# A change to a kernel

A Trainium2 kernel in raw Bass. Each change is traced through the code before it is run; then its result is given, and at the end why.

## The inputs

The reference program's inputs, by name, type and shape:

~~~text
dense_ctx: float32 [1024, 16]
ids: int32 [1024, 32]
tbl_0: float32 [1250, 64]
tbl_1: float32 [12500, 64]
tbl_2: float32 [12500, 64]
tbl_3: float32 [125000, 64]
tbl_4: float32 [125000, 64]
tbl_5: float32 [12500, 64]
tbl_6: float32 [125000, 64]
tbl_7: float32 [1250, 64]
tbl_8: float32 [1000, 64]
tbl_9: float32 [12500, 64]
tbl_10: float32 [1000, 64]
tbl_11: float32 [12500, 64]
tbl_12: float32 [1250, 64]
tbl_13: float32 [1000, 64]
tbl_14: float32 [12500, 64]
tbl_15: float32 [1250, 64]
tbl_16: float32 [1000, 64]
tbl_17: float32 [12500, 64]
tbl_18: float32 [1000, 64]
tbl_19: float32 [1250, 64]
tbl_20: float32 [1250, 64]
tbl_21: float32 [1000, 64]
tbl_22: float32 [1000, 64]
tbl_23: float32 [12500, 64]
tbl_24: float32 [1000, 64]
tbl_25: float32 [1250, 64]
tbl_26: float32 [1250, 64]
tbl_27: float32 [1250, 64]
tbl_28: float32 [1000, 64]
tbl_29: float32 [1000, 64]
tbl_30: float32 [1000, 64]
tbl_31: float32 [1000, 64]
W_top1: float32 [208, 512]
b_top1: float32 [512]
W_top2: float32 [512, 256]
b_top2: float32 [256]
W_top3: float32 [256, 1]
L0_rec_W1: float32 [128, 1024]
L0_rec_b1: float32 [128]
L0_rec_W2: float32 [128, 2048]
L0_rec_b2: float32 [128]
~~~

## The kernel

This version passes the check below. Lines that stand in the diff are not repeated here, as marked.

~~~python
import concourse.bass as bass
from concourse import mybir
from contextlib import ExitStack
B = 1024
F = 32
D = 64
O = 128
H = 64
DENSE = 16
HID1, HID2 = 512, 256
M1, M2 = HID1 // 128, HID2 // 128
P = 128
CB = 8
N = CB * D
CHUNKS = B // CB
PAIRS = CHUNKS // 2
BT = B // P
GS = P // F
PAIR_GATHERS = 2 * CB // GS
ROW = B * D + 1024
SH = P // F
HALF = F // 2
REM = 2 * HALF
# ... lines 24 to 30 stand in the diff
    i32 = mybir.dt.int32
    ALU = mybir.AluOpType
    ACT = mybir.ActivationFunctionType
    ctx = ExitStack()
    with ctx:
        def sb(name, shape, dt=fp32):
            return ctx.enter_context(nc.sbuf_tensor(name, shape, dt))
        def ps(name, shape):
            return ctx.enter_context(nc.psum_tensor(name, shape, fp32))
        def sem(name):
            return ctx.enter_context(nc.semaphore(name))
        emb = nc.dram_tensor("emb_rows", [2 * F, ROW], fp32, kind="Internal")
        ids_n = sb("ids_n", [PAIRS, GS, PAIR_GATHERS, F], i32)
# ... lines 44 to 71 stand in the diff
        wt1a = sb("wt1a", [P, HID1])
        wt1b = sb("wt1b", [P, HID1])
        wt2 = sb("wt2", [P, HID1 // P, HID2])
        wt3 = sb("wt3", [P, HID2 // P])
        bt1 = sb("bt1", [P, HID1 // P])
        bt2 = sb("bt2", [P, HID2 // P])
# ... lines 78 to 87 stand in the diff
        w2staged = pfar[:, 0, :, :]
        w1staged = pfar[:, 1, 0, :]
        hid1 = [pnear[:, 0, :, :], pnear[:, 1, :, :]]
        hid2 = [prod1[:, 2 * h:2 * h + 2, :] for h in range(2)]
        w1_in = sem("w1_in")
        w2_in = sem("w2_in")
        small_in = sem("small_in")
        top_in = sem("top_in")
        ids_in = sem("ids_in")
        ids_float = sem("ids_float")
        ids_turned = sem("ids_turned")
# ... lines 99 to 105 stand in the diff
        ident_ready = sem("ident_ready")
        w1_step = sem("w1_step")
        w1_staged = sem("w1_staged")
        w1_second = sem("w1_second")
        w2_wide = sem("w2_wide")
# ... lines 111 to 128 stand in the diff
        z1_ready = sem("z1_ready")
        z2_ready = sem("z2_ready")
        dense_placed = sem("dense_placed")
        top_mm = sem("top_mm")
        top_ready = sem("top_ready")
# ... lines 134 to 139 stand in the diff
        TOP_DMAS = 7
        def diagonals(wide, shift, row0=0):
            base = wide[:, 64 * row0 + shift:64 * row0 + shift + 1]
            return bass.AP(base.tensor, base.offset, [list(base.ap[0]), [SH, K1], [65, F], [1, SH]])
        def in_tiles(staged):
            return staged.rearrange("o (k i q) -> o k i q", k=K1, i=F)
        def columns(staged):
            return [staged[:, k * P:(k + 1) * P] for k in range(K1)]
        def flat(t):
            return t.rearrange("p k o -> p (k o)")
        W1_TURN = (columns(w1staged), P)
        REM_TURN = (w1rem, 3 * REM)
        FAR_TURNS = [(columns(w2staged[:, h, :]), P) for h in range(A2)]
        NEAR_TURNS = [(columns(w2staged[:, A2 + h, :]), P) for h in range(A2)]
# ... lines 154 to 166 stand in the diff
            nc.gpsimd.memset(ident[:, :], 0.0).then_inc(ident_zero, 1)
            pool.wait_ge(ident_zero, 1)
            nc.gpsimd.affine_select(out=ident[:, :], in_=ident[:, :], compare_op=ALU.not_equal, fill=1.0,
                                    base=0, pattern=[[-1, P]], channel_multiplier=1).then_inc(ident_ready, 1)
# ... lines 171 to 190 stand in the diff
                         ).then_inc(ids_in, 16)
            sp.dma_start(table_row[:, :], a["table_rows"]).then_inc(ids_in, 16)
            sp.dma_start(w1n, a["L0_rec_W1"]).then_inc(w1_in, 16)
            sp.dma_start(w2n, a["L0_rec_W2"]).then_inc(w2_in, 16)
# ... lines 195 to 205 stand in the diff
                    sp.dma_start(far[s][:, k, :], src).then_inc(far_in[s], 16)
            def load_rem(col):
# ... lines 208 to 228 stand in the diff
            sp.dma_start(wt1b[:, :], a["W_top1"][O - H:2 * O - H, :]).then_inc(top_in, 16)
            sp.dma_start(wt2[:, :, :], a["W_top2"].rearrange("(k p) n -> p k n", p=P)).then_inc(top_in, 16)
            with nc.allow_non_contiguous_dma(reason="short columns of biases"):
# ... lines 232 to 253 stand in the diff
            sp.wait_ge(y_stored, 16)
        @block.vector
        def _(dve):
            dve.wait_ge(ids_in, 32)
            nc.vector.tensor_copy(ids_f[:, :, :].rearrange("r g (f q) -> r g f q", q=GS),
                                  ids_n[:, :, :, :].rearrange("r q g f -> r g f q")).then_inc(ids_float, 1)
            dve.wait_ge(ids_turned, 1)
            nc.vector.tensor_scalar(idx_all[:, :, :], tp[0][:, 0:PAIR_GATHERS * PAIRS].rearrange(
                "p (g r) -> p g r", g=PAIR_GATHERS), table_row[:, :], None, ALU.add).then_inc(idx_all_ready, 1)
            dve.wait_ge(w1_in, 16)
            w1im = w1n.rearrange("o (i m) -> o i m", i=F)
            w1mi = w1n.rearrange("o (m i) -> o i m", i=F)
            wide1 = w1wide.rearrange("o (i m) -> o i m", m=2 * F)
            nc.vector.tensor_tensor(wide1[:, :, 0:F], w1im, w1mi, ALU.add)
            nc.vector.tensor_tensor(wide1[:, :, F:2 * F], w1im, w1mi, ALU.add)
            for u in range(2):
                last = nc.vector.memset(w1rem[u], 0.0)
            last.then_inc(w1_step, 1)
            dve.wait_ge(w1_step, 1)
            nc.vector.tensor_copy(w1wide[:, 0:65 * (F - 1) + 1:65], w1n[:, 0:(F + 1) * (F - 1) + 1:F + 1]).then_inc(w1_step, 1)
            w16 = w1wide[:, HALF:HALF + 65 * (HALF - 1) + 1:65]
            nc.vector.tensor_copy(w16hi[:, :], w16).then_inc(w1_step, 1)
            dve.wait_ge(w1_step, 3)
            nc.vector.tensor_copy(in_tiles(w1staged), diagonals(w1wide, 0)).then_inc(w1_staged, 1)
            for u in range(2):
                hi0, lo1, hi2 = (w1rem[u][:, b * REM + u:(b + 1) * REM:2] for b in range(3))
                nc.vector.tensor_copy(hi0, w16hi[:, :].bitcast(fp32))
                nc.vector.tensor_tensor(lo1, w16, w16hi[:, :].bitcast(fp32), ALU.subtract)
                last = nc.vector.tensor_copy(hi2, w16hi[:, :].bitcast(fp32))
            last.then_inc(w1_second, 1)
            dve.wait_ge(w2_in, 16)
            wide2 = w2wide.rearrange("o (h m) -> o h m", m=2 * F)
            nc.vector.tensor_copy(wide2[:, :, 0:F], w2n.rearrange("o (h m) -> o h m", m=F)).then_inc(w2_wide, 1)
            dve.wait_ge(w2_wide, 1)
            dve.wait_ge(w2_second, 1)
            for h in range(A2):
                last = nc.vector.tensor_copy(in_tiles(w2staged[:, h, :]), diagonals(w2wide, SH * K1, F * h))
            last.then_inc(far_staged, 1)
            dve.wait_ge(tp_filled, 1)
# ... lines 293 to 348 stand in the diff
            pe.wait_ge(ident_ready, 1)
            pe.wait_ge(ids_float, 1)
            for g in range(PAIR_GATHERS):
                mm = nc.tensor.transpose(tp[0][:, g * PAIRS:(g + 1) * PAIRS], ids_f[:, g, :],
                                         ident[0:PAIRS, 0:PAIRS])
            mm.then_inc(ids_turned, 1)
            pe.wait_ge(idx_all_ready, 1)
            def turn(n, sources, rows):
                if n >= 2:
                    pe.wait_ge(tp_copied, n - 1)
                for k, src in enumerate(sources):
                    mm = nc.tensor.transpose(tp[n % 2][0:rows, k * P:(k + 1) * P], src, ident[:, :])
                mm.then_inc(tp_filled, 1)
            pe.wait_ge(w1_staged, 1)
            turn(0, *W1_TURN)
# ... lines 364 to 374 stand in the diff
            def layer1(s):
                for k in range(K1):
# ... lines 377 to 406 stand in the diff
            pe.wait_ge(z1_ready, CHUNKS)
            for h in range(2):
                cols = slice(h * N, (h + 1) * N)
                pe.wait_ge(z2_ready, (h + 1) * CHUNKS // 2)
                for m in range(M1):
                    n, mc = h * M1 + m, slice(m * P, (m + 1) * P)
                    if n >= len(top_acc):
                        pe.wait_ge(top_ready, n - len(top_acc) + 1)
                    acc = top_acc[n % len(top_acc)]
                    nc.tensor.matmul(acc[:, :], wt1a[:, mc], z1[:, cols], start=True, stop=False)
                    nc.tensor.matmul(acc[:, :], wt1b[:, mc], z2[:, cols], start=False, stop=True).then_inc(top_mm, 1)
            for h in range(2):
                for m in range(M2):
                    n = 2 * M1 + h * M2 + m
                    pe.wait_ge(top_ready, max((h + 1) * M1, n - len(top_acc) + 1))
                    for k in range(M1):
                        mm = nc.tensor.matmul(top_acc[n % len(top_acc)][:, :], wt2[:, k, m * P:(m + 1) * P],
                                              hid1[h][:, k, :], start=(k == 0), stop=(k == M1 - 1))
                    mm.then_inc(top_mm, 1)
            for h in range(2):
                pe.wait_ge(top_ready, 2 * M1 + (h + 1) * M2)
                for k in range(M2):
                    mm = nc.tensor.matmul(acc2[h][0:1, :], wt3[:, k:k + 1], hid2[h][:, k, :],
                                          start=(k == 0), stop=(k == M2 - 1))
                mm.then_inc(y_mm, 1)
        @block.scalar
        def _(act):
            def relu_sums(acc, bias, rows, z, c, ready):
                for b in range(CB):
                    cols = slice(b * D, (b + 1) * D)
                    ins = nc.scalar.activation(acc[rows, cols], acc[rows, cols], ACT.Relu, bias=bias[rows, :],
# ... lines 438 to 444 stand in the diff
                act.wait_ge(acc2_ready, c + 1)
                relu_sums(acc2[s], bias2, slice(0, P), z2, c, z2_ready)
            def remainder_hi(pair):
                act.wait_ge(rem_prod_ready, pair + 1)
                nc.scalar.copy(rem_parts[0:REM, :], rem_prod[:, :])
                nc.scalar.copy(rem_parts[REM:2 * REM, :], rem_prod[:, :]).then_inc(rem_hi_ready, 1)
            act.wait_ge(ident_ready, 1)
            nc.scalar.activation(y[0:1, 0:1], ident[0:1, 0:1], ACT.Relu)
            act.wait_ge(w2_in, 16)
            nc.scalar.copy(w2wide.rearrange("o (h m) -> o h m", m=2 * F)[:, :, F:2 * F],
                           w2n.rearrange("o (h m) -> o h m", m=F)).then_inc(w2_second, 1)
            act.wait_ge(w2_second, 1)
            act.wait_ge(w2_wide, 1)
            for h in range(A2):
                last = nc.scalar.copy(in_tiles(w2staged[:, A2 + h, :]), diagonals(w2wide, 0, F * h))
            last.then_inc(near_staged, 1)
            remainder_hi(0)
            act.wait_ge(small_in, 16 * SMALL_DMAS)
# ... lines 463 to 481 stand in the diff
            for layer, (ms, bias, hid) in enumerate(((M1, bt1, hid1), (M2, bt2, hid2))):
                for h in range(2):
                    for m in range(ms):
                        n = layer * 2 * M1 + h * ms + m
                        act.wait_ge(top_mm, n + 1)
                        nc.scalar.activation(hid[h][:, m, :], top_acc[n % len(top_acc)][:, :], ACT.Relu,
                                             bias=bias[:, m:m + 1]).then_inc(top_ready, 1)
            for h in range(2):
                act.wait_ge(y_mm, h + 1)
                nc.scalar.copy(y[0:1, h * N:(h + 1) * N], acc2[h][0:1, :]).then_inc(y_ready, 1)
def kernel(**inputs):
    import numpy as _np
    import concourse.bacc as _bacc
    from concourse import mybir as _mybir
    from concourse.bass_utils import run_bass_kernel_spmd as _run
    nc = _bacc.Bacc("TRN2", target_bir_lowering=False, num_devices=1)
    tables = [_np.asarray(inputs.pop(f"tbl_{f}")) for f in range(F)]
    first_row = _np.cumsum([0] + [t.shape[0] for t in tables[:-1]])
    inputs["tables"] = _np.concatenate(tables, axis=0)
    inputs["table_rows"] = _np.repeat(first_row.astype(_np.float32), GS)[:, None]
    arrays, aps = {}, {}
    for name, value in inputs.items():
        v = _np.ascontiguousarray(value)
        arrays[f"in_{name}"] = v
        aps[name] = nc.dram_tensor(f"in_{name}", v.shape, _mybir.dt.from_np(v.dtype), kind="ExternalInput").ap()
    aps["out"] = nc.dram_tensor("out_y", (B, 1), _mybir.dt.float32, kind="ExternalOutput").ap()
    build_dlrm(nc, aps)
    r = _run(nc, [arrays], core_ids=[0])
    return r.results[0]["out_y"]
~~~

## The check

Each version is built for the chip and then run in the instruction-level simulator with its race detector on. The run must end, and the outputs must be finite and agree with the reference within bounds. A version can fail by a data race, a semaphore race, a deadlock, NaN or inf, wrong values, a read of memory that it has not written, or a refusal by the build. The simulator fills memory that was never written with NaN and refuses most reads of bytes that still belong to an earlier tile. The race detector takes semaphore waits and drains, with what follows from them, as order. Queue order serves between TensorE's matmuls and transposes, except in the row-tile case below; on another engine it does not order a compute instruction's write after an earlier compute instruction's read, whatever the distance. It also counts as data races, when nothing orders them, two engines on one PSUM bank and 32-partition quadrant, reads included; two matmuls from different row tiles of one tiling mode into one bank and quadrant; and two Pool instructions in which different Q7 cores both read or both write the same 16 partitions, the cores being counted from each operand's start partition. A wait on an engine's compute instruction covers its earlier compute instructions. Most reads of SBUF or PSUM bytes last written under another tensor's name are refused, padding included.

## Change 1, to the kernel above

~~~diff
--- before.py
+++ after.py
@@ -24,7 +24,9 @@
 K1 = HALF // SH
 K2 = F // SH - K1
 A2 = H // F
-T = A2 * K1
+T_NEAR = A2 * K1
+T_SPLIT = T_NEAR + K2
+U = 6
 def build_dlrm(nc, a):
     fp32 = mybir.dt.float32
     fp32r = mybir.dt.float32r
@@ -44,28 +46,31 @@
         ids_f = sb("ids_f", [PAIRS, PAIR_GATHERS, F * GS])
         table_row = sb("table_row", [P, 1])
         idx_all = sb("idx_all", [P, PAIR_GATHERS, PAIRS], i32)
-        idx = sb("idx", [P, PAIR_GATHERS], i32)
-        gathered = sb("gathered", [P, PAIR_GATHERS, D])
+        idx = [sb(f"idx_{s}", [P, PAIR_GATHERS], i32) for s in range(3)]
+        gathered = [sb(f"gathered_{s}", [P, PAIR_GATHERS, D]) for s in range(3)]
         ident = sb("ident", [P, P])
         bias1 = sb("bias1", [P, 1])
         bias2 = sb("bias2", [P, 1])
         w1T = sb("w1T", [P, K1, O])
         w1remT = sb("w1remT", [3 * REM, 2, O], fp32r)
-        w2T = sb("w2T", [P, T, O])
-        w2nearT = sb("w2nearT", [P, T, O])
+        w2T = sb("w2T", [P, K2, O])
+        w2hi = sb("w2hi", [P, T_SPLIT, O], fp32r)
+        w2lo = sb("w2lo", [P, T_SPLIT, O], fp32r)
         w16hi = sb("w16hi", [P, HALF], fp32r)
         h0 = [sb(f"h0_{s}", [P, N]) for s in range(2)]
-        near = [sb(f"near_{s}", [P, K1, N]) for s in range(2)]
+        near = [sb(f"near_{s}", [P, K1, N]) for s in range(3)]
         far = [sb(f"far_{s}", [P, K2, N]) for s in range(2)]
         rem_a = sb("rem_a", [REM, N])
         rem_b = sb("rem_b", [REM, N])
         rem_prod = sb("rem_prod", [REM, N])
         rem_parts = sb("rem_parts", [3 * REM, N], fp32r)
         prod1 = sb("prod1", [P, K1, N])
-        x1 = [sb(f"x1_{s}", [H, N]) for s in range(2)]
-        x1rep = [sb(f"x1rep_{s}", [P, A2, N]) for s in range(2)]
+        x1 = sb("x1", [H, N])
+        x1rep = sb("x1rep", [P, A2, N])
         pnear = sb("pnear", [P, A2, K1, N])
         pfar = sb("pfar", [P, A2, K2, N])
+        phi = sb("phi", [P, T_SPLIT, N], fp32r)
+        plo = sb("plo", [P, T_SPLIT, N], fp32r)
         z1 = sb("z1", [P, B])
         z2 = sb("z2", [P, B])
         dense_n = sb("dense_n", [P, BT, DENSE])
@@ -78,10 +83,11 @@
         y = sb("y", [1, B])
         acc1 = [ps(f"acc1_{s}", [P, N]) for s in range(2)]
         acc2 = [ps(f"acc2_{s}", [P, N]) for s in range(2)]
-        tp = [ps(f"tp_{s}", [P, N]) for s in range(2)]
+        x1p = [ps(f"x1p_{s}", [P, A2 * N]) for s in range(2)]
+        tp = [x1p[1][:, h * N:(h + 1) * N] for h in range(2)]
         top_acc = [acc1[0], acc1[1], tp[0], tp[1]]
-        w1n = near[1][:, 0:2, :].rearrange("o a n -> o (a n)")
-        w1rem = [near[1][:, 2, 3 * REM * u:3 * REM * (u + 1)] for u in range(2)]
+        w1n = near[2][:, 0:2, :].rearrange("o a n -> o (a n)")
+        w1rem = [near[2][:, 2, 3 * REM * u:3 * REM * (u + 1)] for u in range(2)]
         w2n = far[1][:, :, :].rearrange("o a n -> o (a n)")
         w1wide = prod1[:, :, :].rearrange("o a n -> o (a n)")
         w2wide = pnear[:, :, :, :].rearrange("o a k n -> o (a k n)")
@@ -99,7 +105,7 @@
         idx_all_ready = sem("idx_all_ready")
         idx_ready = sem("idx_ready")
         lookups_begun = sem("lookups_begun")
-        rows_gathered = sem("rows_gathered")
+        rows_gathered = [sem(f"rows_gathered_{s}") for s in range(3)]
         emb_stored = sem("emb_stored")
         top_zero = sem("top_zero")
         ident_zero = sem("ident_zero")
@@ -111,18 +117,29 @@
         w2_second = sem("w2_second")
         far_staged = sem("far_staged")
         near_staged = sem("near_staged")
+        part_hi = sem("part_hi")
         tp_filled = sem("tp_filled")
         tp_copied = sem("tp_copied")
-        near_in = [sem(f"near_in_{s}") for s in range(2)]
+        near_in = [sem(f"near_in_{s}") for s in range(3)]
         far_in = [sem(f"far_in_{s}") for s in range(2)]
-        x1rep_in = [sem(f"x1rep_in_{s}") for s in range(2)]
+        x1rep_in = sem("x1rep_in")
+        x1p_ready = sem("x1p_ready")
         rem_in = sem("rem_in")
         rem_prod_ready = sem("rem_prod_ready")
         rem_hi_ready = sem("rem_hi_ready")
+        rem_lo_ready = sem("rem_lo_ready")
+        stores_begun = sem("stores_begun")
+        copies_begun = sem("copies_begun")
         p1_ready = sem("p1_ready")
         pnear_ready = sem("pnear_ready")
         pfar_ready = sem("pfar_ready")
-        pnear_used = sem("pnear_used")
+        hi_near_ready = sem("hi_near_ready")
+        hi_far_ready = sem("hi_far_ready")
+        lo_near_ready = sem("lo_near_ready")
+        lo_far_ready = sem("lo_far_ready")
+        hi_near_used = sem("hi_near_used")
+        far_used = sem("far_used")
+        lo_used = sem("lo_used")
         acc1_ready = sem("acc1_ready")
         acc2_ready = sem("acc2_ready")
         x1_ready = sem("x1_ready")
@@ -134,6 +151,7 @@
         y_mm = sem("y_mm")
         y_ready = sem("y_ready")
         y_stored = sem("y_stored")
+        GATHERS = 16 * PAIR_GATHERS
         STORES = 16 * 2
         LOADS = 16 * (1 + K1)
         SMALL_DMAS = 3
@@ -154,13 +172,18 @@
         DENSE_TURNS = [([dense_n[:, 4 * h + t, :] for t in range(4)], DENSE) for h in range(2)]
         N_TURNS = 2 + len(FAR_TURNS) + len(NEAR_TURNS) + len(DENSE_TURNS)
         def software_pipeline(eng, step):
-            step(0, 0, 0, True, False)
-            step(1, 0, 1, True, False)
-            with eng.Fori(1, PAIRS - 1) as pair:
-                step(2 * pair, pair, 0, False, False)
-                step(2 * pair + 1, pair, 1, False, False)
-            step(CHUNKS - 2, PAIRS - 1, 0, False, True)
-            step(CHUNKS - 1, PAIRS - 1, 1, False, True)
+            for c in range(U):
+                step(c, 0, c, c)
+            turns = CHUNKS // U - 1
+            with eng.Fori(1, turns) as turn:
+                for u in range(U):
+                    step(turn * U + u, turn, u, None)
+            for c in range(turns * U, CHUNKS):
+                step(c, c // U, c % U, c)
+        def within(at, ahead):
+            return at is None or at + ahead < CHUNKS
+        def begun(at):
+            return at is None or at > 0
         block = ctx.enter_context(nc.Block())
         @block.gpsimd
         def _(pool):
@@ -171,20 +194,43 @@
             nc.gpsimd.memset(wt1a[0:H, :], 0.0)
             nc.gpsimd.memset(z1[0:H, :], 0.0).then_inc(top_zero, 1)
             pool.wait_ge(idx_all_ready, 1)
-            with pool.Fori(0, PAIRS) as pair:
-                nc.gpsimd.tensor_copy(idx[:, :].unsqueeze(2), idx_all[:, :, bass.ds(pair, 1)]).then_inc(idx_ready, 1)
+            def place_idx(pair, s):
+                nc.gpsimd.tensor_copy(idx[s][:, :].unsqueeze(2), idx_all[:, :, bass.ds(pair, 1)]).then_inc(idx_ready, 1)
                 pool.wait_ge(idx_ready, pair + 1)
                 pool.sem_inc(lookups_begun, 1)
+            def gather(g, s):
+                nc.gpsimd.indirect_dma_start(
+                    out=gathered[s][:, g, :], out_offset=None, in_=a["tables"],
+                    in_offset=bass.IndirectOffsetOnAxis(ap=idx[s][:, g:g + 1], axis=0)).then_inc(rows_gathered[s], 16)
+            for pair in range(3):
+                place_idx(pair, pair)
                 for g in range(PAIR_GATHERS):
-                    nc.gpsimd.indirect_dma_start(
-                        out=gathered[:, g, :], out_offset=None, in_=a["tables"],
-                        in_offset=bass.IndirectOffsetOnAxis(ap=idx[:, g:g + 1], axis=0)).then_inc(rows_gathered, 16)
-                pool.wait_ge(rows_gathered, 16 * PAIR_GATHERS * pair + 16 * PAIR_GATHERS)
-                at = pair * (2 * N)
-                for f0 in (0, F):
-                    dst = bass.AP(emb, f0 * ROW + at, [[ROW, F], [PAIR_GATHERS * D, GS], [1, PAIR_GATHERS * D]])
-                    pool.dma_start(dst, gathered[:, :, :]).then_inc(emb_stored, 16)
-                pool.wait_ge(emb_stored, STORES * pair + STORES)
+                    gather(g, pair)
+            def step(c, turn, u, at):
+                pair, odd = turn * (U // 2) + u // 2, u % 2
+                if not odd and within(at, 2):
+                    pool.wait_ge(rem_in, 32 * pair + 64)
+                    pool.wait_ge(rem_lo_ready, pair + 1)
+                    nc.gpsimd.tensor_tensor(rem_prod[:, :], rem_a[:, :], rem_b[:, :], ALU.mult).then_inc(rem_prod_ready, 1)
+                if within(at, 2):
+                    pool.wait_ge(acc1_ready, c + 2)
+                    pool.wait_ge(near_in[(u + 2) % 3], LOADS * (turn * (U // 3)) + LOADS * ((u + 2) // 3 + 1))
+                    nc.gpsimd.tensor_tensor(prod1[:, :, :], near[(u + 2) % 3][:, :, :],
+                                            h0[odd][:, :].unsqueeze(1).to_broadcast([P, K1, N]), ALU.mult
+                                            ).then_inc(p1_ready, 1)
+                if not odd and within(at, 2):
+                    pool.wait_ge(rem_hi_ready, pair + 2)
+                    pool.wait_ge(p1_ready, c + 3)
+                    nc.gpsimd.tensor_tensor(rem_parts[2 * REM:3 * REM, :], rem_prod[:, :],
+                                            rem_parts[0:REM, :].bitcast(fp32), ALU.subtract).then_inc(rem_lo_ready, 1)
+                    pool.wait_ge(rem_lo_ready, pair + 2)
+                if within(at, 7 - odd):
+                    if not odd:
+                        pool.wait_ge(emb_stored, STORES * pair + STORES)
+                        place_idx(pair + 3, u // 2)
+                    for g in range(2 * odd, 2 * odd + 2):
+                        gather(g, u // 2)
+            software_pipeline(pool, step)
         @block.sync
         def _(sp):
             sp.dma_start(ids_n[:, :, :, :], a["ids"].rearrange("(r q g) f -> r q g f", q=GS, g=PAIR_GATHERS)
@@ -195,11 +241,11 @@
             sp.dma_start(bias1[:, :], a["L0_rec_b1"].rearrange("(p one) -> p one", one=1)).then_inc(small_in, 16)
             sp.dma_start(bias2[:, :], a["L0_rec_b2"].rearrange("(p one) -> p one", one=1)).then_inc(small_in, 16)
             sp.dma_start(dense_n[:, :, :], a["dense_ctx"].rearrange("(t p) c -> p t c", p=P)).then_inc(small_in, 16)
-            def load_near(col, s):
-                sp.dma_start(h0[s][:, :], bass.AP(emb, col, [[ROW, F], [0, SH], [1, N]])).then_inc(near_in[s], 16)
+            def load_near(col, s2, s3):
+                sp.dma_start(h0[s2][:, :], bass.AP(emb, col, [[ROW, F], [0, SH], [1, N]])).then_inc(near_in[s3], 16)
                 for k in range(K1):
                     src = bass.AP(emb, SH * k * ROW + col, [[ROW, F], [ROW, SH], [1, N]])
-                    sp.dma_start(near[s][:, k, :], src).then_inc(near_in[s], 16)
+                    sp.dma_start(near[s3][:, k, :], src).then_inc(near_in[s3], 16)
             def load_far(col, s):
                 for k in range(K2):
                     src = bass.AP(emb, SH * (K1 + k) * ROW + col, [[ROW, F], [ROW, SH], [1, N]])
@@ -208,21 +254,34 @@
                 for t, f0 in ((rem_a, 0), (rem_b, HALF)):
                     src = bass.AP(emb, f0 * ROW + col, [[ROW, HALF], [N, 2], [1, N]])
                     sp.dma_start(t[:, :], src).then_inc(rem_in, 16)
-            def replicate_x1(s):
+            def replicate_x1():
                 for h in range(A2):
-                    src = x1[s][F * h:F * (h + 1), :].unsqueeze(1).to_broadcast([F, SH, N])
-                    sp.dma_start(x1rep[s][:, h, :], src).then_inc(x1rep_in[s], 16)
+                    src = x1[F * h:F * (h + 1), :].unsqueeze(1).to_broadcast([F, SH, N])
+                    sp.dma_start(x1rep[:, h, :], src).then_inc(x1rep_in, 16)
+            def store_rows(pair, s, fills):
+                sp.wait_ge(rows_gathered[s], GATHERS * fills)
+                sp.sem_inc(stores_begun, 1)
+                for f0 in (0, F):
+                    dst = bass.AP(emb, f0 * ROW + pair * (2 * N), [[ROW, F], [PAIR_GATHERS * D, GS], [1, PAIR_GATHERS * D]])
+                    sp.dma_start(dst, gathered[s][:, :, :]).then_inc(emb_stored, 16)
+            store_rows(0, 0, 1)
             sp.wait_ge(emb_stored, STORES)
             load_rem(0)
-            load_near(0, 0)
+            load_near(0, 0, 0)
             load_far(0, 0)
-            sp.wait_ge(tp_copied, 2)
-            load_near(N, 1)
+            load_near(N, 1, 1)
+            store_rows(1, 1, 1)
+            sp.wait_ge(x1_ready, 1)
+            replicate_x1()
             sp.wait_ge(w2_wide, 1)
             sp.wait_ge(w2_second, 1)
             load_far(N, 1)
-            sp.wait_ge(x1_ready, 1)
-            replicate_x1(0)
+            sp.wait_ge(emb_stored, 2 * STORES)
+            sp.wait_ge(rem_prod_ready, 1)
+            load_rem(2 * N)
+            sp.wait_ge(tp_copied, 2)
+            sp.wait_ge(p1_ready, 1)
+            load_near(2 * N, 0, 2)
             sp.wait_ge(top_zero, 1)
             sp.dma_start(wt1a[0:DENSE, :], a["W_top1"][2 * O - H:2 * O - H + DENSE, :]).then_inc(top_in, 16)
             sp.dma_start(wt1a[H:P, :], a["W_top1"][0:O - H, :]).then_inc(top_in, 16)
@@ -232,22 +291,26 @@
                 sp.dma_start(wt3[:, :], a["W_top3"].rearrange("(k p) one -> p (k one)", p=P)).then_inc(top_in, 16)
                 sp.dma_start(bt1[:, :], a["b_top1"].rearrange("(k p) -> p k", p=P)).then_inc(top_in, 16)
                 sp.dma_start(bt2[:, :], a["b_top2"].rearrange("(k p) -> p k", p=P)).then_inc(top_in, 16)
-            def step(c, pair, s, first, last):
-                if not last:
-                    if s == 0:
-                        sp.wait_ge(emb_stored, STORES * pair + 2 * STORES)
+            def step(c, turn, u, at):
+                pair, odd = turn * (U // 2) + u // 2, u % 2
+                if within(at, 1):
+                    sp.wait_ge(x1_ready, c + 2)
+                    sp.sem_inc(copies_begun, 1)
+                    sp.wait_ge(x1p_ready, c + 1)
+                    replicate_x1()
+                if odd and within(at, 3):
+                    sp.wait_ge(emb_stored, STORES * pair + 3 * STORES)
+                    sp.wait_ge(rem_prod_ready, pair + 2)
+                    load_rem((c + 3) * N)
+                if within(at, 3):
                     sp.wait_ge(pnear_ready, c + 1)
-                    load_near((c + 2) * N, s)
-                    if s == 0:
-                        load_rem((c + 2) * N)
-                if not (last and s == 1):
-                    sp.wait_ge(x1_ready, c + 2)
-                    if not (first and s == 0):
-                        sp.wait_ge(pfar_ready, c)
-                    replicate_x1(1 - s)
-                if not last:
+                    sp.wait_ge(p1_ready, c + 2)
+                    load_near((c + 3) * N, 1 - odd, u % 3)
+                if within(at, 2):
                     sp.wait_ge(pfar_ready, c + 1)
-                    load_far((c + 2) * N, s)
+                    load_far((c + 2) * N, odd)
+                if not odd and within(at, 5):
+                    store_rows(pair + 2, (u // 2 + 2) % 3, turn + (u // 2 + 2) // 3 + 1)
             software_pipeline(sp, step)
             sp.wait_ge(y_ready, 2)
             sp.dma_start(a["out"].rearrange("b one -> one b"), y[:, :]).then_inc(y_stored, 16)
@@ -293,56 +356,57 @@
             nc.vector.tensor_copy(flat(w1T[:, :, :]), tp[0][:, 0:K1 * P]).then_inc(tp_copied, 1)
             dve.wait_ge(tp_filled, 2)
             nc.vector.tensor_copy(flat(w1remT[:, :, :]), tp[1][0:3 * REM, 0:2 * P]).then_inc(tp_copied, 1)
-            for h in range(A2):
-                dve.wait_ge(tp_filled, 3 + h)
-                nc.vector.tensor_copy(flat(w2T[:, K2 * h:K2 * (h + 1), :]), tp[h][:, :]).then_inc(tp_copied, 1)
-            for h in range(A2):
-                dve.wait_ge(tp_filled, 5 + h)
-                nc.vector.tensor_copy(flat(w2nearT[:, K1 * h:K1 * (h + 1), :]), tp[h][:, :]).then_inc(tp_copied, 1)
+            dve.wait_ge(tp_filled, 3)
+            nc.vector.tensor_copy(flat(w2T[:, :, :]), tp[0][:, :]).then_inc(tp_copied, 1)
+            for h in range(T_SPLIT // K1):
+                hi, lo = (flat(w[:, K1 * h:K1 * (h + 1), :]) for w in (w2hi, w2lo))
+                dve.wait_ge(tp_filled, 4 + h)
+                nc.vector.tensor_copy(hi, tp[1 - h % 2][:, :]).then_inc(part_hi, 1)
+                dve.wait_ge(part_hi, h + 1)
+                nc.vector.tensor_tensor(lo, tp[1 - h % 2][:, :], hi.bitcast(fp32), ALU.subtract).then_inc(tp_copied, 1)
             dve.wait_ge(top_zero, 1)
             for h in range(2):
                 dve.wait_ge(tp_filled, 7 + h)
                 last = nc.vector.tensor_copy(z1[0:DENSE, h * N:(h + 1) * N], tp[h][0:DENSE, :])
                 last.then_inc(tp_copied, 1)
             last = None
-            def remainder_products(pair):
-                dve.wait_ge(rem_in, 32 * pair + 32)
-                nc.vector.tensor_tensor(rem_prod[:, :], rem_a[:, :], rem_b[:, :], ALU.mult).then_inc(rem_prod_ready, 1)
-            def products1(pair, s):
-                dve.wait_ge(near_in[s], LOADS * pair + LOADS)
-                return nc.vector.tensor_tensor(prod1[:, :, :], near[s][:, :, :],
-                                               h0[s][:, :].unsqueeze(1).to_broadcast([P, K1, N]), ALU.mult)
-            def remainder_lo(pair):
-                dve.wait_ge(rem_hi_ready, pair + 1)
-                return nc.vector.tensor_tensor(rem_parts[2 * REM:3 * REM, :], rem_prod[:, :],
-                                               rem_parts[0:REM, :].bitcast(fp32), ALU.subtract)
-            remainder_products(0)
-            products1(0, 0)
-            remainder_lo(0).then_inc(p1_ready, 1)
+            def products1(s):
+                dve.wait_ge(near_in[s], LOADS)
+                nc.vector.tensor_tensor(prod1[:, :, :], near[s][:, :, :],
+                                        h0[s][:, :].unsqueeze(1).to_broadcast([P, K1, N]), ALU.mult).then_inc(p1_ready, 1)
+            dve.wait_ge(rem_in, 32)
+            nc.vector.tensor_tensor(rem_prod[:, :], rem_a[:, :], rem_b[:, :], ALU.mult).then_inc(rem_prod_ready, 1)
+            dve.wait_ge(rem_hi_ready, 1)
+            nc.vector.tensor_tensor(rem_parts[2 * REM:3 * REM, :], rem_prod[:, :],
+                                    rem_parts[0:REM, :].bitcast(fp32), ALU.subtract).then_inc(rem_lo_ready, 1)
+            products1(0)
             dve.wait_ge(acc1_ready, 1)
-            products1(0, 1).then_inc(p1_ready, 1)
+            products1(1)
             def products2(out, h0part, s, k):
                 return nc.vector.tensor_tensor(
                     out, h0part.unsqueeze(1).to_broadcast([P, A2, k, N]),
-                    x1rep[s][:, :, :].unsqueeze(2).to_broadcast([P, A2, k, N]), ALU.mult)
-            def step(c, pair, s, first, last):
-                begun = not (first and s == 0)
-                dve.wait_ge(x1rep_in[s], 16 * A2 * pair + 16 * A2)
-                if begun:
-                    dve.wait_ge(pnear_used, c)
-                products2(pnear[:, :, :, :], near[s][:, :, :], s, K1).then_inc(pnear_ready, 1)
-                dve.wait_ge(far_in[s], 16 * K2 * pair + 16 * K2)
-                if begun:
-                    dve.wait_ge(acc2_ready, c)
-                products2(pfar[:, :, :, :], far[s][:, :, :], s, K2).then_inc(pfar_ready, 1)
-                if not last:
-                    if s == 0:
-                        remainder_products(pair + 1)
-                    dve.wait_ge(acc1_ready, c + 2)
-                    done = products1(pair + 1, s)
-                    if s == 0:
-                        done = remainder_lo(pair + 1)
-                    done.then_inc(p1_ready, 1)
+                    x1p[s][:, :].rearrange("p (a n) -> p a n", a=A2).unsqueeze(2).to_broadcast([P, A2, k, N]), ALU.mult)
+            def low(parts, whole):
+                return nc.vector.tensor_tensor(plo[:, parts, :], whole.rearrange("p a k n -> p (a k) n"),
+                                               phi[:, parts, :].bitcast(fp32), ALU.subtract)
+            def step(c, turn, u, at):
+                odd = u % 2
+                dve.wait_ge(x1p_ready, c + 1)
+                dve.wait_ge(near_in[u % 3], LOADS * (turn * (U // 3)) + LOADS * (u // 3 + 1))
+                if begun(at):
+                    dve.wait_ge(lo_near_ready, c)
+                products2(pnear[:, :, :, :], near[u % 3][:, :, :], odd, K1).then_inc(pnear_ready, 1)
+                dve.wait_ge(far_in[odd], 16 * K2 * (turn * (U // 2)) + 16 * K2 * (u // 2 + 1))
+                if begun(at):
+                    dve.wait_ge(lo_far_ready, c)
+                    dve.wait_ge(far_used, c)
+                products2(pfar[:, :, :, :], far[odd][:, :, :], odd, K2).then_inc(pfar_ready, 1)
+                dve.wait_ge(hi_near_ready, c + 1)
+                if begun(at):
+                    dve.wait_ge(lo_used, c)
+                low(slice(0, T_NEAR), pnear[:, :, :, :]).then_inc(lo_near_ready, 1)
+                dve.wait_ge(hi_far_ready, c + 1)
+                low(slice(T_NEAR, T_SPLIT), pfar[:, 0:1, :, :]).then_inc(lo_far_ready, 1)
             software_pipeline(dve, step)
         @block.tensor
         def _(pe):
@@ -364,11 +428,11 @@
             pe.wait_ge(w1_second, 1)
             turn(1, *REM_TURN)
             pe.wait_ge(far_staged, 1)
-            for h in range(A2):
-                turn(2 + h, *FAR_TURNS[h])
+            turn(2, *FAR_TURNS[1])
             pe.wait_ge(near_staged, 1)
             for h in range(A2):
-                turn(4 + h, *NEAR_TURNS[h])
+                turn(3 + h, *NEAR_TURNS[h])
+            turn(5, *FAR_TURNS[0])
             pe.wait_ge(small_in, 16 * SMALL_DMAS)
             for h in range(2):
                 turn(6 + h, *DENSE_TURNS[h])
@@ -377,30 +441,42 @@
                     nc.tensor.matmul(acc1[s][:, :], w1T[:, k, :], prod1[:, k, :], start=(k == 0), stop=False)
                 nc.tensor.matmul(acc1[s][:, :], w1remT[:, s, :], rem_parts[:, :],
                                  start=False, stop=True).then_inc(acc1_ready, 1)
-            def layer2_far(s):
-                for t in range(T):
-                    mm = nc.tensor.matmul(acc2[s][:, :], w2T[:, t, :], pfar[:, t // K2, t % K2, :],
-                                          start=False, stop=(t == T - 1))
-                mm.then_inc(acc2_ready, 1)
-            def layer2_near(c, s):
-                pe.wait_ge(pnear_ready, c + 1)
-                for t in range(T):
-                    mm = nc.tensor.matmul(acc2[s][:, :], w2nearT[:, t, :], pnear[:, t // K1, t % K1, :],
-                                          start=(t == 0), stop=False)
-                mm.then_inc(pnear_used, 1)
-            pe.wait_ge(p1_ready, 1)
-            layer1(0)
-            def step(c, pair, s, first, last):
-                if not first:
+            def high(s, parts):
+                for t in parts:
+                    nc.tensor.matmul(acc2[s][:, :], w2lo[:, t, :], phi[:, t, :], start=(t == 0), stop=False)
+                    mm = nc.tensor.matmul(acc2[s][:, :], w2hi[:, t, :], phi[:, t, :], start=False, stop=(t == T_SPLIT - 1))
+                return mm
+            def low(s, parts):
+                for t in parts:
+                    mm = nc.tensor.matmul(acc2[s][:, :], w2hi[:, t, :], plo[:, t, :], start=False, stop=False)
+                return mm
+            def whole(s):
+                for k in range(K2):
+                    mm = nc.tensor.matmul(acc2[s][:, :], w2T[:, k, :], pfar[:, 1, k, :], start=False, stop=False)
+                return mm
+            pe.wait_ge(rem_lo_ready, 1)
+            for c in range(2):
+                pe.wait_ge(p1_ready, c + 1)
+                layer1(c)
+            def step(c, turn, u, at):
+                pair, odd = turn * (U // 2) + u // 2, u % 2
+                pe.wait_ge(hi_near_ready, c + 1)
+                if at is None or at >= 2:
                     pe.wait_ge(z2_ready, c - 1)
-                layer2_near(c, s)
-                if not (last and s == 1):
-                    pe.wait_ge(p1_ready, c + 2)
-                    if not (first and s == 0):
-                        pe.wait_ge(z1_ready, c)
-                    layer1(1 - s)
+                high(odd, range(0, T_NEAR)).then_inc(hi_near_used, 1)
+                if within(at, 2):
+                    pe.wait_ge(p1_ready, c + 3)
+                    pe.wait_ge(rem_lo_ready, pair + 2)
+                    pe.wait_ge(z1_ready, c + 1)
+                    layer1(odd)
                 pe.wait_ge(pfar_ready, c + 1)
-                layer2_far(s)
+                whole(odd).then_inc(far_used, 1)
+                pe.wait_ge(lo_near_ready, c + 1)
+                low(odd, range(0, T_NEAR))
+                pe.wait_ge(lo_far_ready, c + 1)
+                low(odd, range(T_NEAR, T_SPLIT)).then_inc(lo_used, 1)
+                pe.wait_ge(hi_far_ready, c + 1)
+                high(odd, range(T_NEAR, T_SPLIT)).then_inc(acc2_ready, 1)
             software_pipeline(pe, step)
             pe.wait_ge(top_in, 16 * TOP_DMAS)
             pe.wait_ge(tp_copied, N_TURNS)
@@ -438,7 +514,7 @@
                                                accum_out=z[rows, bass.ds(c * CB + b, 1)])
                 ins.then_inc(ready, 1)
             def hidden1(s):
-                nc.scalar.activation(x1[s][:, :], acc1[s][0:H, :], ACT.Relu, bias=bias1[0:H, :]).then_inc(x1_ready, 1)
+                nc.scalar.activation(x1[:, :], acc1[s][0:H, :], ACT.Relu, bias=bias1[0:H, :]).then_inc(x1_ready, 1)
             def direct1(c, s):
                 relu_sums(acc1[s], bias1, slice(H, P), z1, c, z1_ready)
             def direct2(c, s):
@@ -463,19 +539,37 @@
             act.wait_ge(acc1_ready, 1)
             hidden1(0)
             direct1(0, 0)
-            def step(c, pair, s, first, last):
-                begun = not (first and s == 0)
-                if not (last and s == 1):
+            def copy_x1rep(s):
+                nc.scalar.copy(x1p[s][:, :], x1rep[:, :, :].rearrange("p a n -> p (a n)")).then_inc(x1p_ready, 1)
+            act.wait_ge(x1rep_in, 16 * A2)
+            copy_x1rep(0)
+            def step(c, turn, u, at):
+                pair, odd = turn * (U // 2) + u // 2, u % 2
+                if within(at, 1):
                     act.wait_ge(acc1_ready, c + 2)
-                    if begun:
-                        act.wait_ge(x1rep_in[1 - s], 16 * A2 * (pair + s))
-                    hidden1(1 - s)
-                if begun:
-                    direct2(c - 1, 1 - s)
-                if s == 0 and not last:
+                    act.wait_ge(x1rep_in, 16 * A2 * c + 16 * A2)
+                    hidden1(1 - odd)
+                if not odd and within(at, 2):
                     remainder_hi(pair + 1)
-                if not (last and s == 1):
-                    direct1(c + 1, 1 - s)
+                act.wait_ge(pnear_ready, c + 1)
+                if begun(at):
+                    act.wait_ge(hi_near_used, c)
+                nc.scalar.copy(phi[:, 0:T_NEAR, :], pnear[:, :, :, :].rearrange("p a k n -> p (a k) n")).then_inc(hi_near_ready, 1)
+                if within(at, 1):
+                    act.wait_ge(x1rep_in, 16 * A2 * c + 32 * A2)
+                    if begun(at):
+                        act.wait_ge(pfar_ready, c)
+                    else:
+                        act.wait_ge(tp_copied, N_TURNS)
+                    copy_x1rep(1 - odd)
+                act.wait_ge(pfar_ready, c + 1)
+                if begun(at):
+                    act.wait_ge(acc2_ready, c)
+                nc.scalar.copy(phi[:, T_NEAR:T_SPLIT, :], pfar[:, 0, :, :]).then_inc(hi_far_ready, 1)
+                if begun(at):
+                    direct2(c - 1, 1 - odd)
+                if within(at, 1):
+                    direct1(c + 1, 1 - odd)
             software_pipeline(act, step)
             direct2(CHUNKS - 1, 1)
             act.wait_ge(top_in, 16 * TOP_DMAS)
~~~

### Trace

1. Hunks in order.
- Constants: T_NEAR = 8, T_SPLIT = 12, U = 6.
- Buffers: idx and gathered times 3, near times 3, one x1 and one x1rep, w2T [P,4,O], new w2hi/w2lo/phi/plo in fp32r, x1p in PSUM with tp as halves of x1p[1]. w1n and w1rem move to near[2].
- Semaphores: rows_gathered and near_in become lists of three; hi/lo/used/x1p_ready sems are new; pnear_used goes.
- software_pipeline: six steps, a loop, eight tail steps.
- Pool: gathers run ahead, plus remainder and layer-1 products. SP: emb stores, new load order. DVE: hi/lo weights, products2 from PSUM, `low`. PE: high, whole, low. ACT: x1rep copy into PSUM and phi copies.

2. Space. The printed large tiles per partition: near 24 KiB, far 16, pnear and pfar 32, phi and plo 48, w2hi and w2lo 12, remainder tiles 8, prod1 8, z1/z2/y 12, top weights 8, the rest about 24. That is about 192 KiB, against roughly 208 usable in the Trainium skill's SBUF page. PSUM: acc1 2 banks, acc2 2, x1p 2×2, exactly 8.

3. Loop bounds. `turns` = 128//6 − 1 = 20, so Fori(1, 20) covers c = 6..119 and the tail 120..127 uses c//6 and c%6. U is divisible by 2 and 3, so u%3 = c%3 and u//2 = pair%3.

4. Weight turns. n=2 puts FAR[1] in tp[0] and DVE copies it to w2T after tp_filled 3; `whole` pairs it with pfar[:,1]. n=3,4,5 hold NEAR[0], NEAR[1], FAR[0] in tp[1], tp[0], tp[1]; DVE reads `tp[1 - h % 2]` at 4, 5, 6, the same banks. FAR[0] meets phi[8:12], copied from pfar[:,0]. tp_copied totals 1+1+1+3+2 = 8 = N_TURNS, and turn n's wait for n−1 frees its bank.

5. Could x1p[1] be written while tp is still in use? ACT's first copy there is in step 0 and waits `tp_copied, N_TURNS`. Later copies, for chunk c+1, wait `pfar_ready, c`, which ends chunk c−1's reads of that slot. DVE meanwhile reads the other slot, so other banks. At the end, PE reaches top_acc after pfar_ready 128.

6. emb_stored has stores and waits on different engines. Can Pool's `STORES * pair + STORES` be met by a mix of stores? SP waits 32 before store 1, 64 before store 2 (step 0), 96 in step 1 before store 3 in step 2. Stores are serial, so every multiple of 32 names one set. Last: c=122 stores pair 63, and c=123 waits 61·32+96 = 2048.

7. Gather slots. `place_idx(pair + 3, u // 2)` overwrites idx and gathered of pair after that pair's emb_stored, itself behind `rows_gathered[s]` at 64 per fill. Fill number turn+(u//2+2)//3+1 is (pair+2)//3+1. Last placement: c=120 gives pair 63, its other gathers at c=121. Its store is at 122.

8. near and h0. Chunk c+3 goes to near[u%3], h0[1−odd], after `pnear_ready, c + 1` and `p1_ready, c + 2`, which end chunk c's near reads and chunk c+1's h0 reads. Pool's fill for c+2 is 2·turn+(u+2)//3+1; at u=4 that is 2t+3, as (6t+6)//3+1. Prologue near[2] waits tp_copied 2 for w1n and w1rem, and p1_ready 1 for h0[0]. far: fill 3t+u//2+1, reload after pfar_ready c+1.

9. prod1 and remainder now have DVE then Pool as writer. Pool's first product waits acc1_ready 2, after DVE's p1_ready 2. rem_prod is rewritten after rem_lo_ready pair+1, which follows ACT's copies. rem_parts[0:64] is rewritten by ACT after `acc1_ready, c + 2` at even c, so both layer1 reads of that pair are done. The increments of p1_ready, rem_prod_ready and rem_lo_ready by two engines are chained by these waits.

10. ool writes rem_parts at partition 64 from inputs at 0, so cores 0 and 1 write partitions that Pool's product into prod1 writes with cores 4 and 5. The Trainium skill's GPSIMD page says Pool instructions are no barrier between cores. Here `pool.wait_ge(p1_ready, c + 3)` stands before it and `pool.wait_ge(rem_lo_ready, pair + 2)` after. Its own input rem_prod is covered by rem_hi_ready.

11. x1 and x1rep are single now. hidden1 of chunk c+1 waits x1rep_in 32(c+1), so the copies of chunk c have ended; the next replicate needs x1_ready c+2 and x1p_ready c+1. No count can be met early, since replicate c+1 is issued only after hidden1 c+1.

12. pnear: DVE overwrites after lo_near_ready c, which follows hi_near_ready c, so both readers are done. pfar adds far_used c for PE. phi near: ACT waits hi_near_used c, and pnear_ready c+1 lies behind lo_near_ready c, so DVE's phi read is covered. phi far: acc2_ready c and pfar_ready c+1, which lies behind lo_far_ready c. plo: lo_used c, after all `low` matmuls.

13. acc2[odd]: only w2lo at t=0 has start=True, after `z2_ready, c - 1`, i.e. direct2(c−2). The near high, whole, low, and far high products follow, ending at t=11. acc1[odd] for c+2 waits z1_ready c+1. hi·hi + lo·hi + hi·lo drops only the low-low term.

14. Deadlock, step 0: Pool makes rem_prod (2) from rem_in 64; ACT has hidden1(1), then remainder_hi(1); Pool low; PE high near, layer1 of chunk 2 with p1_ready 3 and z1_ready 1; DVE pfar; ACT copies x1rep after SP's replicate, then phi far; DVE low; PE finishes. PE in step c needs direct1(c), at the end of ACT step c−1, which needs acc2_ready c−1 from PE step c−2. No cycle. Prologue SP waits x1_ready 1, which depends on load_near(0), load_rem(0) and staging, all issued earlier. Tail: PE at c=125 needs rem_lo_ready 64, made at c=124.

15. Operands. products2 has one PSUM input, as VectorE requires; Pool touches only SBUF; `low` reads SBUF only. ACT writes 4-byte data across two PSUM banks; the Trainium skill limits a matmul to one bank and names no such limit for ScalarE.

16. Reused storage at the end: hid1 on pnear is written after top_mm, behind PE's lo_near_ready 128 and hi_near_ready 128. hid2 on prod1 follows the last layer1.

17. No fault follows from the printed lines. The riskiest new access is Pool's shifted write into rem_parts, closed by `pool.wait_ge(p1_ready, c + 3)` and the rem_lo_ready wait after it; the two-bank ACT write is the next risk. The forecast is a pass.

Verdict before the run: it passes the check (chance of passing: 80 in 100).

### Result

The version passed the check. It also gave the right result on a Trainium2 chip.

## Why change 1 passed

A near version failed with a semaphore race:

~~~text
SemaphoreRace: SP (I-401) waits for semaphore $110 rows_gathered >= 64, which can be met by Pool (I-65) (incremented it to 16), Pool (I-68) (incremented it to 32), Pool (I-71) (incremented it to 48), Pool (I-74) (incremented it to 64) and also by Pool (I-80) (incremented it to 80), Pool (I-83) (incremented it to 96), Pool (I-86) (incremented it to 112), Pool (I-89) (incremented it to 128): on hardware the wait may pass after either.
~~~

From that version to this one (the hunks that bear on the fault; 4 others are left out):

~~~diff
--- before.py
+++ after.py
@@ -106,5 +106,5 @@
         idx_ready = sem("idx_ready")
         lookups_begun = sem("lookups_begun")
-        rows_gathered = sem("rows_gathered")
+        rows_gathered = [sem(f"rows_gathered_{s}") for s in range(3)]
         emb_stored = sem("emb_stored")
         top_zero = sem("top_zero")
@@ -200,5 +202,5 @@
                 nc.gpsimd.indirect_dma_start(
                     out=gathered[s][:, g, :], out_offset=None, in_=a["tables"],
-                    in_offset=bass.IndirectOffsetOnAxis(ap=idx[s][:, g:g + 1], axis=0)).then_inc(rows_gathered, 16)
+                    in_offset=bass.IndirectOffsetOnAxis(ap=idx[s][:, g:g + 1], axis=0)).then_inc(rows_gathered[s], 16)
             for pair in range(3):
                 place_idx(pair, pair)
@@ -255,10 +259,11 @@
                     src = x1[F * h:F * (h + 1), :].unsqueeze(1).to_broadcast([F, SH, N])
                     sp.dma_start(x1rep[:, h, :], src).then_inc(x1rep_in, 16)
-            def store_rows(pair, s):
-                sp.wait_ge(rows_gathered, GATHERS * pair + GATHERS)
+            def store_rows(pair, s, fills):
+                sp.wait_ge(rows_gathered[s], GATHERS * fills)
+                sp.sem_inc(stores_begun, 1)
                 for f0 in (0, F):
                     dst = bass.AP(emb, f0 * ROW + pair * (2 * N), [[ROW, F], [PAIR_GATHERS * D, GS], [1, PAIR_GATHERS * D]])
                     sp.dma_start(dst, gathered[s][:, :, :]).then_inc(emb_stored, 16)
-            store_rows(0, 0)
+            store_rows(0, 0, 1)
             sp.wait_ge(emb_stored, STORES)
             load_rem(0)
@@ -266,5 +271,5 @@
             load_far(0, 0)
             load_near(N, 1, 1)
-            store_rows(1, 1)
+            store_rows(1, 1, 1)
             sp.wait_ge(x1_ready, 1)
             replicate_x1()
@@ -305,5 +311,5 @@
                     load_far((c + 2) * N, odd)
                 if not odd and within(at, 5):
-                    store_rows(pair + 2, (u // 2 + 2) % 3)
+                    store_rows(pair + 2, (u // 2 + 2) % 3, turn + (u // 2 + 2) // 3 + 1)
             software_pipeline(sp, step)
             sp.wait_ge(y_ready, 2)
~~~

The place most easily broken is the gather count. Pool's prologue issues the gathers of pairs 0, 1 and 2 with no wait for data between them, so up to twelve are in flight. SP's `store_rows` must see exactly its own four landed.

In the near version all added to one `rows_gathered`. The message shows the wait for 64 open to I-65, I-68, I-71 and I-74 (to 64) and also to I-80, I-83, I-86 and I-89 (to 128). These are likely the gathers of pairs 0 and 1, and the wait likely that of `store_rows(0, 0)`.

The deciding rule is in the message: a wait that unordered increments can meet in two ways may pass after either; the Trainium skill's DMA page adds that a DMA's completion arrives as separate +1 writes from engines that finish independently. Two DMAs in flight on one semaphore can therefore fill a count before the first has landed, and the store could copy stale rows.

Here each slot counts alone: `sp.wait_ge(rows_gathered[s], GATHERS * fills)`, with GATHERS = 64. Slot s is refilled only after Pool's `emb_stored` wait at `STORES * pair + STORES`. The stores that satisfy it are issued after SP passed the slot's previous wait. All four gathers of a fill are needed for its 64, so no other gather can stand in.

The trace in hindsight. Step 7 decided it: refills of a slot stand behind `emb_stored`, "itself behind `rows_gathered[s]` at 64 per fill". Step 6 supplies the serial stores; its 2048 recounts as 61·32 + 96, and pair 63 is the last at c=122.



Step 7 does not say that gathers of three pairs overlap, which is why one shared count fails. Step 17 instead ranks Pool's write into `rem_parts` as riskiest; the near version's message does not reach that place. The chip result supports step 15's two-bank ScalarE write. The race detector's pass covers the printed orders.

To carry over. When a change lets several DMA fills run ahead, check for each wait whether a later fill's increments on that semaphore are ordered neither after the wait nor after the increments it counts. Give each slot its own semaphore, and check that its refill stands behind the previous wait on it or behind the increments which that wait counted.
